# A change to a kernel

A Trainium2 kernel in Tile for eight cores. Each change is traced through the code before it is run; then its result is given, and at the end why.

## The inputs

From the reference program:

~~~python
kernel_name = 'mk_adj_preln_d2_adj_256_b15b07'
~~~

The reference program's inputs, by name, type and shape, before any split over the cores:

~~~text
x: bfloat16 [64, 256, 256]
adj: bfloat16 [64, 256, 256]
L0_gnn_w_se: bfloat16 [3, 256]
L0_gnn_b_se: bfloat16 [3]
L0_gnn_conv1_w: bfloat16 [256, 256, 1]
L0_gnn_bn1_g: bfloat16 [256]
L0_gnn_bn1_b: bfloat16 [256]
L0_gnn_bn1_m: bfloat16 [256]
L0_gnn_bn1_v: bfloat16 [256]
L0_gnn_conv2_w: bfloat16 [256, 256, 17]
L0_gnn_bn2_g: bfloat16 [256]
L0_gnn_bn2_b: bfloat16 [256]
L0_gnn_bn2_m: bfloat16 [256]
L0_gnn_bn2_v: bfloat16 [256]
L0_gnn_w_msg: bfloat16 [256, 256]
L0_gnn_b_msg: bfloat16 [256]
L0_gnn_w_ih: bfloat16 [768, 512]
L0_gnn_b_ih: bfloat16 [768]
L0_gnn_w_hh: bfloat16 [768, 256]
L0_gnn_b_hh: bfloat16 [768]
L1_gnn_weight: bfloat16 [512, 256]
L1_gnn_bias: bfloat16 [256]
~~~

## The kernel

This version passes the check below.

~~~python
import contextlib
from concourse import mybir, bass
from concourse.libnrt import PhysicalAddress, get_dma_mask_from_physical, logical_to_physical_core_id
AF = mybir.ActivationFunctionType
ALU = mybir.AluOpType
BF = mybir.dt.bfloat16
F32 = mybir.dt.float32
EPS = 1e-5
ARMS = 512
GROUPS = [list(range(8))]
O_W2, O_SL, O_IH, O_HH, O_US, O_X, O_D, O_E, O_UG, O_XC = 0, 4352, 0, 6144, 9472, 16640, 25344, 36224, 46016, 103360
def input_shard_spec():
    sh = ("core_a", "core_b", "hbm")
    return {"x": (sh, None, None), "adj": (sh, None, None), "L0_gnn_conv2_w": ("core_a", "hbm", None)}
def send_to_rank0(tc, cc, sem, dst, src):
    for arm in tc.SwitchCoreId([mybir.EngineType.Pool], n=ARMS):
        rank = arm.logical % 8
        to = logical_to_physical_core_id(arm.logical - rank, arm.node_id_4)
        pa = PhysicalAddress.from_phys(to, node_id=arm.node_id_4)
        cc.remote_dma(dst[:, rank], src, remote_sem=sem, pid=pa.pnc, routing_id=pa.rid,
                      dma_engine_mask=get_dma_mask_from_physical(arm.pa.phys, to))
        if rank == 0:
            peers = [logical_to_physical_core_id(arm.logical + r, arm.node_id_4) for r in range(8)]
            total = sum(bin(get_dma_mask_from_physical(p, to)).count("1") for p in peers)
            cc.wait_inc(sem, total, acquire=[dst])
class Stream:
    def __init__(self, gen, t0, t1, work, after=(), lag=0.0):
        self.gen, self.t0, self.t1, self.work = gen, t0, t1, work
        self.after, self.lag = after, lag
        self.spent = self.ready = 0.0
        self.end = None
    def due(self):
        return self.t0 + (self.t1 - self.t0) * self.spent / self.work
    def start(self):
        if any(a.end is None for a in self.after):
            return None
        return max([self.ready] + [a.end + self.lag for a in self.after])
def schedule(streams):
    now = 0.0
    live = list(streams)
    while live:
        starts = [(st.start(), st) for st in live]
        starts = [(t, st) for t, st in starts if t is not None]
        now = max(now, min(t for t, _ in starts))
        st = min((x for t, x in starts if t <= now), key=lambda x: x.due())
        try:
            cost, delay = next(st.gen)
            now += cost
            st.spent += cost
            st.ready = now + delay
        except StopIteration:
            st.end = max(st.ready, 0.0)
            live.remove(st)
def chain(*gs):
    for g in gs:
        yield from g
def drain(g):
    for _ in g:
        pass
def kernel(tc, ins, outs):
    nc = tc.nc
    x, adj, out = ins["x"], ins["adj"], outs[0]
    NS = 8
    NP = NS // 2
    U = 34
    L = 8 * U
    sub, add, mult = ALU.subtract, ALU.add, ALU.mult
    PE = mybir.EngineType.PE
    with contextlib.ExitStack() as stack:
        cst = stack.enter_context(tc.sbuf_pool(name="cst", bufs=1))
        wk = stack.enter_context(tc.sbuf_pool(name="wk", bufs=2))
        ps = stack.enter_context(tc.psum_pool(name="ps", bufs=1))
        ov = stack.enter_context(tc.sbuf_pool(name="ov", bufs=1))
        def mmt(name="mm"):
            return ps.tile([128, 512], F32, name=name, tag="mm", bufs=6)
        def tpt(name="tp"):
            return ps.tile([128, 1024], BF, name=name, tag="tp", bufs=2)
        idn = cst.tile([128, 128], BF, name="idn")
        mhalf = cst.tile([128, 4], F32, name="mhalf")
        x_sb = cst.tile([128, 16, 256], BF, name="x_sb")
        xr = x[:, :, :].rearrange("b (t p) d -> p (b t) d", p=128)
        ar = adj[:, :, :].rearrange("b (t p) d -> p (b t) d", p=128)
        w2 = ov.tile([128, 128, 17], BF, name="w2", offset=O_W2)
        vec = cst.tile([128, 32], BF, name="vec")
        vrow = {}
        for nm in ("bn1_v", "bn2_v", "bn1_g", "bn2_g", "bn1_m", "bn2_m", "bn1_b", "bn2_b", "b_ih", "b_hh"):
            vrow[nm] = 2 * len(vrow) if nm != "b_hh" else 22
        row = 28
        def vload(eng, nm):
            src = ins["L0_gnn_" + nm]
            n = src.shape[0] // 128
            eng.dma_start(out=vec[:, vrow[nm]:vrow[nm] + n], in_=src[:].rearrange("(r p) -> p r", p=128))
        w1 = cst.tile([128, 2, 256], BF, name="w1")
        wse = cst.tile([128, 256], BF, name="wse")
        bse = cst.tile([128, 3], BF, name="bse")
        wm = cst.tile([128, 2, 256], BF, name="wm")
        adj_sb = ov.tile([128, NP, 4, 256], BF, name="adj_sb", offset=O_XC)
        bmb = cst.tile([128, 256], BF, name="bmb")
        brow = cst.tile([128, 256], BF, name="brow")
        wih = ov.tile([128, 6, 512], BF, name="wih", offset=O_IH)
        whh = ov.tile([128, 6, 256], BF, name="whh", offset=O_HH)
        wl1 = cst.tile([128, 4, 256], BF, name="wl1")
        SLR = [ov.tile([128, 1280], BF, name="SLR%d" % h, offset=(O_SL, O_XC + 4096)[h]) for h in range(2)]
        SL = [t[:, 0:1024].rearrange("p (s t m) -> p s t m", s=4, t=2) for t in SLR]
        SR = [t[:, 1024:1280].rearrange("p (t s c) -> p t s c", t=2, s=4) for t in SLR]
        def xload(eng, a, b):
            eng.dma_start(out=x_sb[:, a:b, :], in_=xr[:, a:b, :])
        xload(nc.sync, 0, 4)
        vload(nc.scalar, "bn2_v")
        vload(nc.sync, "bn1_v")
        vload(nc.scalar, "bn2_g")
        xload(nc.sync, 4, 8)
        nc.scalar.dma_start(out=w1[:], in_=ins["L0_gnn_conv1_w"][:, :, :].rearrange("(t p) i k -> p t (i k)", p=128))
        nc.sync.dma_start(out=w2[:], in_=ins["L0_gnn_conv2_w"][:, :, :])
        vload(nc.scalar, "bn1_g")
        xload(nc.sync, 8, 16)
        for p in range(0, NP, 2):
            nc.sync.dma_start(out=adj_sb[:, p:p + 2].rearrange("p a t d -> p (a t) d"), in_=ar[:, 4 * p:4 * p + 8, :])
        nc.gpsimd.memset(idn[:], 0.0)
        nc.gpsimd.affine_select(out=idn[:], in_=idn[:], compare_op=ALU.not_equal, fill=1.0, base=0,
                                pattern=[[-1, 128]], channel_multiplier=1)
        nc.gpsimd.memset(mhalf[:], -0.5)
        nc.gpsimd.memset(wse[:], 0.0)
        nc.vector.memset(brow[:], 0.0)
        vload(nc.scalar, "b_ih")
        vload(nc.scalar, "b_hh")
        nc.scalar.dma_start(out=wse[0:3, :], in_=ins["L0_gnn_w_se"][:, :])
        for nm in ("bn1_m", "bn1_b", "bn2_m", "bn2_b"):
            vload(nc.gpsimd, nm)
        nc.scalar.dma_start(out=bse[:], in_=ins["L0_gnn_b_se"][:].unsqueeze(0).to_broadcast([128, 3]))
        nc.sync.dma_start(out=wm[:], in_=ins["L0_gnn_w_msg"][:, :].rearrange("(t p) i -> p t i", p=128))
        nc.sync.dma_start(out=bmb[:], in_=ins["L0_gnn_b_msg"][:].unsqueeze(0).to_broadcast([128, 256]))
        nc.sync.dma_start(out=brow[0:1, :], in_=ins["L1_gnn_bias"][:].unsqueeze(0))
        nc.vector.memset(SLR[0][:], 0.0)
        def late_loads():
            yield
            nc.sync.dma_start(out=wih[:], in_=ins["L0_gnn_w_ih"][:, :].rearrange("(t p) i -> p t i", p=128))
            nc.sync.dma_start(out=whh[:], in_=ins["L0_gnn_w_hh"][:, :].rearrange("(t p) i -> p t i", p=128))
            nc.sync.dma_start(out=wl1[:], in_=ins["L1_gnn_weight"][:, :].rearrange("(t p) i -> p t i", p=128))
        X = [ov.tile([128, 2, 4, L], BF, name="X%d" % h, offset=O_X + 4352 * h) for h in range(2)]
        D = ov.tile([128, 2, 10, L], BF, name="D", offset=O_D)
        E = ov.tile([128, 2, 9, L], BF, name="E", offset=O_E)
        e0 = cst.tile([128, 128], BF, name="e0")
        def diag(h):
            v = SLR[h][:, 0:1152].rearrange("p (s x) -> p s x", x=288)
            return v[:, :, 0:256].rearrange("p s (t m) -> p s t m", t=2)
        def ones(h):
            nc.gpsimd.memset(diag(h)[:, :, :, 9:11], 1.0)
            nc.gpsimd.memset(SR[h][:, :, :, 11:13], 1.0)
        def fills():
            for h in range(2):
                xv = X[h][:].rearrange("p e q (r u) -> p (e q r) u", u=U)
                nc.gpsimd.memset(xv[:, :, 0:1], 0.0)
                nc.gpsimd.memset(xv[:, :, U - 1:U], 0.0)
                if h == 0:
                    ones(0)
                yield
            nc.gpsimd.memset(e0[:], 0.0)
            nc.gpsimd.memset(e0[0:1, :], 1.0)
            yield
        P1 = tc.manual_schedule(engines={PE, mybir.EngineType.SP, mybir.EngineType.DVE, mybir.EngineType.Pool, mybir.EngineType.Activation})
        P1.__enter__()
        bnv = cst.tile([128, 4], F32, name="bnv")
        sc = cst.tile([128, 4], F32, name="sc")
        bi = cst.tile([128, 4], F32, name="bi")
        sco = cst.tile([128, 1], F32, name="sco")
        vT = cst.tile([128, 32], F32, name="vT")
        brz = cst.tile([128, 4], F32, name="brz")
        bih, bhh = vrow["b_ih"], vrow["b_hh"]
        pid = nc.vector.partition_id()
        spid = nc.sync.snap(nc.sync.partition_id())
        g8 = nc.vector.snap((pid % 4 // 2) * 8)
        ot = nc.vector.snap(pid // 4)
        def vectors():
            nc.vector.tensor_scalar(bnv[:], vec[:, 0:4], EPS, None, op0=add)
            nc.gpsimd.tensor_tensor(bnv[:], bnv[:], mhalf[:], op=ALU.pow)
            yield
            nc.vector.tensor_tensor(sc[:], bnv[:], vec[:, 4:8], op=mult)
            nc.vector.tensor_copy(sco[:], sc[:, bass.ds(ot + 2, 1)])
            yield
            nc.vector.tensor_tensor(bi[:], sc[:], vec[:, 8:12], op=mult)
            nc.vector.tensor_tensor(bi[:], vec[:, 12:16], bi[:], op=sub)
            yield
            nc.vector.tensor_copy(vT[:, bih:28], vec[:, bih:28])
            nc.vector.tensor_tensor(brz[:], vec[:, bih:bih + 4], vec[:, bhh:bhh + 4], op=add)
            yield
        US = ov.tile([128, 28, 128], BF, name="US", offset=O_US)
        CUT = (0, 3, 9, 19, 28)
        UG = [ov.tile([128, 8, 128 * (b - a)], BF, name="UG%d" % q, offset=O_UG + 2048 * a) for q, (a, b) in enumerate(zip(CUT, CUT[1:]))]
        SLOT = (16, 19, 22, 25, 9, 3, 6, 12, 0, 15)
        def cweights():
            w2c = wk.tile([128, 128, 8], BF, name="w2c", tag="gT")
            w2t = wk.tile([128, 128], BF, name="w2t", tag="pb")
            nc.vector.tensor_scalar(w2c[:], w2[:, :, bass.ds(g8, 8)], sco[:, 0:1], None, op0=mult)
            nc.vector.tensor_scalar(w2t[:], w2[:, :, 16], sco[:, 0:1], None, op0=mult)
            yield
            tp = tpt()
            for k in range(8):
                nc.tensor.transpose(tp[:, k * 128:(k + 1) * 128], w2c[:, :, k], idn[:])
            nc.scalar.activation(US[:, 16:28].rearrange("p (k x) o -> p x k o", x=3)[:, 0:2],
                                 tp[:].rearrange("p (x k o) -> p x k o", x=2, k=4), AF.Copy)
            tp = tpt()
            nc.tensor.transpose(tp[:, 0:128], w2t[:], idn[:])
            yield
            c6 = US[:, 16:28].rearrange("p (a x) o -> p a x o", x=6)
            c3 = US[:, 0:15].rearrange("p (a x) o -> p a x o", x=3)
            ctx = tc.collective(replica_groups=GROUPS, shared_outs=[u[:] for u in UG], sems=4, alternate_barrier_sems=True)
            cc = ctx.__enter__()
            def send(q):
                a, b = CUT[q], CUT[q + 1]
                cc.remote_dma_broadcast_einops(UG[q][:], US[:, a:b].rearrange("p k o -> p (k o)"),
                                               remote_sem=cc.sems[q], repeat="R p f -> S p R f")
            nc.vector.tensor_tensor(c3[:, 1:3, 0:2], US[:, 16:22].rearrange("p (a x) o -> p a x o", x=3)[:, :, 0:2],
                                    US[:, 22:28].rearrange("p (a x) o -> p a x o", x=3)[:, :, 0:2], op=add)
            nc.vector.tensor_tensor(US[:, 0:2], US[:, 3:5], US[:, 6:8], op=add)
            nc.vector.tensor_tensor(c3[:, 0:3, 2], c3[:, 0:3, 0], c3[:, 0:3, 1], op=add)
            send(0)
            yield
            send(1)
            nc.vector.tensor_copy(US[:, 15], tp[:, 0:128])
            nc.vector.tensor_tensor(c3[:, 3:5, 0:2], c6[:, :, 0:2], c6[:, :, 3:5], op=add)
            nc.vector.tensor_tensor(c3[:, 3:5, 2], c3[:, 3:5, 0], c3[:, 3:5, 1], op=add)
            t3 = US[:, 16:28].rearrange("p (a x) o -> p a x o", x=3)
            nc.vector.tensor_tensor(t3[:, :, 2], t3[:, :, 0], t3[:, :, 1], op=add)
            send(2)
            send(3)
            for q in range(4):
                cc.wait_inc(cc.sems[q], 16, acquire=[UG[q][:]])
            ctx.__exit__(None, None, None)
            yield
        def wmat(m, x, v, i, o):
            sl = SLOT[m] + x
            q = max(j for j in range(4) if CUT[j] <= sl)
            c = (sl - CUT[q]) * 128
            return UG[q][:, 4 * o + 2 * v + i, c:c + 128]
        def copy(eng, o, i):
            if eng is nc.scalar:
                nc.scalar.activation(o, i, AF.Copy)
            else:
                nc.vector.tensor_copy(o, i)
        def wtrans(dst, src, nk, no, engs):
            for k0 in range(nk):
                tp = tpt()
                for o in range(no):
                    nc.tensor.transpose(tp[:, o * 128:(o + 1) * 128], src[:, o, k0 * 128:(k0 + 1) * 128], idn[:])
                copy(engs[k0 % len(engs)], dst[:, k0, :], tp[:, 0:no * 128])
                yield 0.066 * no, 0.2
        w1T = cst.tile([128, 2, 256], BF, name="w1T")
        wmT = cst.tile([128, 2, 256], BF, name="wmT")
        wsT = cst.tile([128, 2, 4], BF, name="wsT")
        wihT = cst.tile([128, 4, 768], BF, name="wihT")
        whhT = cst.tile([128, 2, 768], BF, name="whhT")
        def ln_stats(src, t0, nt):
            g = ln_steps(src, t0, nt)
            next(g)
            return next(g)
        def ln_steps(src, t0, nt):
            st = wk.tile([128, 4, 6], F32, name="st")
            mv = wk.tile([128, 4, 2], F32, name="mv")
            rs = wk.tile([128, 4], F32, name="rs")
            for t in range(nt // 2):
                nc.vector.bn_stats(st[:, t, :], src[:, t0 + t, :])
            yield
            for t in range(nt // 2, nt):
                nc.vector.bn_stats(st[:, t, :], src[:, t0 + t, :])
            for t in range(nt):
                nc.vector.bn_aggr(mv[:, t, :], st[:, t, :])
            nc.vector.tensor_scalar(rs[:, 0:nt], mv[:, 0:nt, 1], EPS, None, op0=add)
            nc.gpsimd.tensor_tensor(rs[:, 0:nt], rs[:, 0:nt], mhalf[:, 0:nt], op=ALU.pow)
            yield mv, rs
        def ln_apply(src, dst, t0, nt, mv, rs, pool_tiles=(), act_tiles=()):
            if pool_tiles or act_tiles:
                nm = wk.tile([128, 4], F32, name="nm")
                nc.vector.scalar_tensor_tensor(nm[:, 0:nt], mv[:, 0:nt, 0], -1.0, rs[:, 0:nt], op0=mult, op1=mult)
            for t in range(nt):
                if t in pool_tiles:
                    nc.gpsimd.tensor_scalar(dst[:, t, :], src[:, t0 + t, :], rs[:, t:t + 1], nm[:, t:t + 1],
                                            op0=mult, op1=add)
                elif t in act_tiles:
                    nc.scalar.activation(dst[:, t, :], src[:, t0 + t, :], AF.Identity, scale=rs[:, t:t + 1], bias=nm[:, t:t + 1])
                else:
                    nc.vector.tensor_scalar(dst[:, t, :], src[:, t0 + t, :], mv[:, t, 0:1], rs[:, t:t + 1], op0=sub, op1=mult)
        hT = [cst.tile([128, 2, 1024], BF, name="hT%d" % h) for h in range(2)]
        def head(p):
            lg = ln_steps(x_sb, 4 * p, 4)
            next(lg)
            if p == 1:
                yield
            mv, rs = next(lg)
            yield
            xn = wk.tile([128, 4, 256], BF, name="xn", tag="f32")
            ln_apply(x_sb, xn, 4 * p, 4, mv, rs, pool_tiles=(3,), act_tiles=(2,))
            yield
            tp = tpt()
            for i in range(2):
                for t in range(4):
                    nc.tensor.transpose(tp[:, i * 512 + t * 128:i * 512 + (t + 1) * 128], xn[:, t, i * 128:(i + 1) * 128], idn[:])
            if p == 1:
                nc.vector.tensor_scalar(hT[p // 2][:, :, (p % 2) * 512:(p % 2 + 1) * 512], tp[:].rearrange("p (i n) -> p i n", i=2), 0.0, None, op0=ALU.max)
            else:
                nc.scalar.activation(hT[p // 2][:, :, (p % 2) * 512:(p % 2 + 1) * 512], tp[:].rearrange("p (i n) -> p i n", i=2), AF.Relu)
            yield 0.5, 1.3
            for o in range(2):
                acc = mmt()
                for k in range(2):
                    nc.tensor.matmul(acc[:], w1T[:, k, o * 128:(o + 1) * 128], hT[p // 2][:, k, (p % 2) * 512:(p % 2 + 1) * 512],
                                     start=(k == 0), stop=(k == 1))
                s0 = 2 * (p % 2)
                nc.scalar.activation(X[p // 2][:].rearrange("p e q (i s u) -> p (e q) i s u", i=2, s=4)[:, :, o, s0:s0 + 2, 1:33],
                                     acc[:].rearrange("p (s u r) -> p r s u", s=2, r=8), AF.Relu,
                                     bias=bi[:, o:o + 1], scale=sc[:, o:o + 1])
            yield 1.05, 1.5
        def xform(h):
            V, G = nc.vector, nc.gpsimd
            xt = X[h]
            def nx(t, a, n):
                f = t[:].rearrange("p e q n -> p (e q n)")[:, a * L + 1:(a + n) * L + 1]
                return f.rearrange("p (a n) -> p a n", a=n)
            def bc(ap, n):
                return ap.unsqueeze(1).to_broadcast([128, n, L])
            def tt(eng, o, a, b):
                eng.tensor_tensor(o, a, b, op=sub)
            def ee(eng, a, b):
                tt(eng, E[:, 0, a - 1:b - 1], D[:, 0, a:b], D[:, 1, a:b])
                n = (b - a) * L - 1
                de, do, eo = (t.rearrange("p a n -> p (a n)") for t in (D[:, 0], D[:, 1], E[:, 1]))
                tt(eng, eo[:, (a - 1) * L:(a - 1) * L + n], de[:, a * L + 1:a * L + 1 + n], do[:, a * L:a * L + n])
            tt(V, E[:, 0, 0], xt[:, 0, 3], xt[:, 1, 3])
            tt(V, E[:, 1, 0:1], nx(xt, 3, 1), xt[:, 1, 3:4])
            tt(G, D[:, :, 4], xt[:, :, 1], xt[:, :, 3])
            tt(V, D[:, :, 2], xt[:, :, 2], xt[:, :, 3])
            ee(V, 2, 3)
            yield
            tt(V, D[:, 0, 3:6:2], xt[:, 1, 0:2], bc(xt[:, 0, 3], 2))
            tt(V, D[:, 1, 3:6:2], nx(xt, 0, 2), bc(xt[:, 1, 3], 2))
            tt(G, D[:, :, 0], xt[:, :, 0], xt[:, :, 1])
            tt(G, D[:, :, 1], xt[:, :, 2], xt[:, :, 1])
            ee(V, 3, 6)
            yield
            tt(V, D[:, :, 6:8], D[:, :, 0:2], D[:, :, 2:4])
            tt(V, D[:, 0, 8:10], D[:, 1, 0:2], D[:, 0, 2:4])
            tt(V, D[:, 1, 8:10], nx(D, 0, 2), D[:, 1, 2:4])
            ee(V, 6, 10)
            yield
        adjT = cst.tile([128, NS, 2, 256], BF, name="adjT")
        xnT = [cst.tile([128, 2, 1024], BF, name="xnT%d" % h) for h in range(2)]
        SLT = cst.tile([128, NS, 2, 128], BF, name="SLT")
        SRT = cst.tile([128, 2, 256], BF, name="SRT")
        def sprep(h):
            if h == 1:
                nc.vector.memset(SLR[1][:], 0.0)
                ones(1)
                yield 0.0, 0.0
            sp = mmt("sp")
            for j in range(8):
                c = j * 128
                for k in range(2):
                    nc.tensor.matmul(sp[:, j * 4:j * 4 + 4], hT[h][:, k, c:c + 128], wsT[:, k, :],
                                     start=(j == 0 and k == 0), stop=(j == 7 and k == 1), skip_group_check=True)
            s32 = wk.tile([128, 8, 3], F32, name="s32")
            nc.vector.tensor_tensor(s32[:], sp[:, 0:32].rearrange("p (j c) -> p j c", c=4)[:, :, 0:3],
                                    bse[:].unsqueeze(1).to_broadcast([128, 8, 3]), op=add)
            hl = wk.tile([128, 8, 8], BF, name="hl")
            sq = wk.tile([128, 8, 3], F32, name="sq")
            nsq = wk.tile([128, 8], F32, name="nsq")
            nc.vector.tensor_copy(hl[:, :, 0:3], s32[:])
            nc.vector.tensor_tensor(hl[:, :, 3:6], s32[:], hl[:, :, 0:3], op=sub)
            nc.vector.tensor_tensor(sq[:], s32[:], s32[:], op=mult)
            nc.vector.tensor_reduce(nsq[:], sq[:], axis=mybir.AxisListType.X, op=add, negate=True)
            nc.vector.tensor_copy(hl[:, :, 6], nsq[:])
            nc.vector.tensor_tensor(hl[:, :, 7], nsq[:], hl[:, :, 6], op=sub)
            hv = hl[:].rearrange("p (s t) c -> p s t c", t=2)
            R = SR[h].rearrange("p t s c -> p s t c")
            Lt = diag(h)
            nc.gpsimd.tensor_copy(R[:, :, :, 0:6], hv[:, :, :, 0:6])
            nc.gpsimd.tensor_copy(R[:, :, :, 6:9], hv[:, :, :, 0:3])
            nc.gpsimd.tensor_copy(R[:, :, :, 9:11], hv[:, :, :, 6:8])
            nc.gpsimd.tensor_scalar(Lt[:, :, :, 0:3], hv[:, :, :, 0:3], 2.0, None, op0=mult)
            nc.gpsimd.tensor_scalar(Lt[:, :, :, 3:9], hv[:, :, :, 0:6], 2.0, None, op0=mult)
            nc.gpsimd.tensor_copy(Lt[:, :, :, 11:13], hv[:, :, :, 6:8])
            yield 0.45, 5.0
            tp = tpt()
            for t in range(2):
                nc.tensor.transpose(tp[:, t * 128:(t + 1) * 128], SR[h][:, t].rearrange("p s c -> p (s c)"), idn[:])
            nc.vector.tensor_copy(SRT[:, h, :], tp[:, 0:256])
            tp = tpt()
            for s in range(4):
                for t in range(2):
                    c = (s * 2 + t) * 128
                    nc.tensor.transpose(tp[:, c:c + 128], SL[h][:, s, t, :], idn[:])
            nc.vector.tensor_copy(SLT[:, 4 * h:4 * h + 4, :, :].rearrange("p s t m -> p (s t m)"), tp[:])
            yield 0.66, 1.2
        def adjt(p):
            tp = tpt()
            for s in range(2):
                for m in range(2):
                    for n in range(2):
                        c = s * 512 + m * 256 + n * 128
                        nc.tensor.transpose(tp[:, c:c + 128], adj_sb[:, p, s * 2 + n, m * 128:(m + 1) * 128], idn[:])
            copy(nc.scalar, adjT[:, 2 * p:2 * p + 2, :, :].rearrange("p s m n -> p (s m n)"), tp[:])
            yield 0.53, 1.2
        def mp(p):
            AT = wk.tile([128, 2, 2, 256], BF, name="AT", tag="gT")
            msg = wk.tile([128, 2, 2, 256], BF, name="msg", tag="h2")
            for s in range(2):
                b = 2 * p + s
                dp = mmt("dp")
                for m in range(2):
                    nc.tensor.matmul(dp[:, m * 256:(m + 1) * 256], SLT[:, b, m, :], SRT[:, b // 4, :],
                                     start=(m == 0), stop=(m == 1), skip_group_check=True)
                nc.scalar.activation(AT[:, s, :, :].rearrange("p m n -> p (m n)"), dp[:], AF.Exp)
                nc.vector.tensor_tensor(AT[:, s], AT[:, s], adjT[:, b], op=mult)
                mg = mmt("mg")
                for m in range(2):
                    o = mg[:, m * 256:(m + 1) * 256]
                    for k in range(2):
                        c = b % 4 * 256 + m * 128
                        nc.tensor.matmul(o, hT[b // 4][:, k, c:c + 128], wmT[:, k, :], start=(m == 0 and k == 0), stop=(m == 1 and k == 1),
                                         skip_group_check=True)
                nc.vector.tensor_tensor(msg[:, s], mg[:].rearrange("p (m d) -> p m d", m=2),
                                        bmb[:].unsqueeze(1).to_broadcast([128, 2, 256]), op=add)
                mf = msg[:, s].rearrange("p m d -> p (m d)")
                nc.vector.tensor_scalar(mf, mf, 0.0, None, op0=ALU.max)
                yield 0.8, 0.0 if s == 0 else 2.5
            for d in range(2):
                xp = mmt("xp")
                for s in range(2):
                    for m in range(2):
                        nc.tensor.matmul(xp[:, s * 256:(s + 1) * 256], msg[:, s, m, d * 128:(d + 1) * 128], AT[:, s, m, :],
                                         start=(s == 0 and m == 0), stop=(s == 1 and m == 1), skip_group_check=True)
                copy(nc.scalar, xnT[p // 2][:, d, (p % 2) * 512:(p % 2 + 1) * 512], xp[:])
            yield 1.05, 0.7
        xcT = [ov.tile([128, 2, 1024], BF, name="xcT%d" % h, offset=O_XC + 4096 * h) for h in range(2)]
        def conv(h):
            xv = X[h][:].rearrange("p e q (i s u) -> p e q i s u", i=2, s=4)
            dv = D[:].rearrange("p e a (i s u) -> p e a i s u", i=2, s=4)
            evv = E[:].rearrange("p e a (i s u) -> p e a i s u", i=2, s=4)
            VI = [(v, i) for v in range(2) for i in range(2)]
            def shared(m, j):
                acc = mmt()
                odd = xv[:, 1, 3] if j == 0 else dv[:, 1, j + 1]
                for o in range(2):
                    for n, (v, i) in enumerate(VI):
                        nc.tensor.matmul(acc[:, o * 128:(o + 1) * 128], wmat(m, 2, v, i, o), odd[:, i, :, v:v + 32],
                                         start=(o == 0 and n == 0), stop=(o == 1 and n == 3), skip_group_check=True)
                return acc[:, 0:256]
            def comp(m, j, tap16=False):
                acc = mmt()
                for o in range(2):
                    for e in range(2):
                        for n, (v, i) in enumerate(VI):
                            nc.tensor.matmul(acc[:, o * 256 + e * 128:o * 256 + (e + 1) * 128], wmat(m, e, v, i, o), evv[:, e, j, i, :, v:v + 32],
                                             start=(o == 0 and e == 0 and n == 0), stop=(not tap16 and o == 1 and e == 1 and n == 3),
                                             skip_group_check=True)
                    if tap16:
                        for i in range(2):
                            nc.tensor.matmul(acc[:, o * 256:(o + 1) * 256], wmat(9, 0, 0, i, o), xv[:, :, m, i, :, 2:34].rearrange("p e s u -> p e s u"),
                                             start=False, stop=(o == 1 and i == 1), skip_group_check=True)
                    if o == 0:
                        yield 0.53 + 0.26 * tap16, 0.0
                return acc
            def s2(t):
                return t.rearrange("p (o n) -> p o n", o=2)
            def small(name):
                return wk.tile([128, 256], BF, name=name, bufs=1)
            e11 = wk.tile([128, 256], F32, name="e11", bufs=1)
            nc.scalar.activation(e11[:], shared(8, 0), AF.Copy)
            p11 = yield from comp(8, 0)
            s11 = wk.tile([128, 512], F32, name="s11", tag="f32")
            for o in range(2):
                nc.scalar.activation(s11[:, o * 256:(o + 1) * 256], p11[:, o * 256:(o + 1) * 256], AF.Identity, bias=bi[:, 2 + o:3 + o])
            yield 1.1, 0.0
            z, ea = [], []
            for m, j in ((5, 1), (6, 2)):
                t = small("ea%d" % j)
                nc.vector.tensor_tensor(t[:], shared(m, j), e11[:], op=add)
                ea.append(t)
                p = yield from comp(m, j)
                t = wk.tile([128, 512], BF, name="z%d" % j, bufs=1)
                nc.vector.tensor_tensor(t[:], p[:], s11[:], op=add)
                z.append(t)
                yield 1.1, 0.0
            hv = hT[h][:].rearrange("p o (n e q) -> p o q e n", e=2, q=4)
            ws, ec = [], []
            for m, j in ((4, 3), (7, 4)):
                ed = shared(m, j)
                for k in range(2):
                    t = small("ec%d" % (2 * (j - 3) + k))
                    nc.vector.tensor_tensor(t[:], ed, ea[k][:], op=add)
                    ec.append(t)
                p = yield from comp(m, j)
                sx = wk.tile([128, 512], BF, name="sx", bufs=2)
                nc.scalar.activation(sx[:], p[:], AF.Copy)
                for k in range(2):
                    w = wk.tile([128, 512], BF, name="w", bufs=4)
                    nc.gpsimd.tensor_tensor(w[:].rearrange("p (o e n) -> p o e n", o=2, e=2), sx[:].rearrange("p (o e n) -> p o e n", o=2, e=2),
                                            hv[:, :, 2 * (j - 3) + k], op=add)
                    nc.vector.tensor_tensor(w[:], w[:], z[k][:], op=add)
                    ws.append(w)
                yield 1.1, 0.0
            for c in range(4):
                ed = shared(c, 5 + c)
                w, t = ws[c], ec[c]
                nc.vector.tensor_tensor(t[:], ed, t[:], op=add)
                wv = w[:].rearrange("p (o e n) -> p o e n", o=2, e=2)
                nc.vector.tensor_tensor(wv, wv, s2(t[:]).unsqueeze(2).to_broadcast([128, 2, 2, 128]), op=add)
                acc = yield from comp(c, 5 + c, True)
                y = wk.tile([128, 512], BF, name="y")
                nc.vector.tensor_tensor(y[:], acc[:], w[:], op=add)
                nc.scalar.activation(xcT[h][:].rearrange("p o (n e q) -> p q o e n", e=2, q=4)[:, c],
                                     y[:].rearrange("p (o e n) -> p o e n", o=2, e=2), AF.Relu)
                yield 1.33, 0.0
        every = [ov.tile([128, 8, 512], BF, name="ev%d" % b, offset=8192 * b) for b in range(NS)]
        GT = {}
        CC = {}
        def cc_of(g):
            if g not in CC:
                if g - 1 in CC:
                    CC[g - 1][0].__exit__(None, None, None)
                ctx = tc.collective(replica_groups=GROUPS, shared_outs=[e[:] for e in every[GRP[g][0]:GRP[g][1]]], sems=GRP[g][1] - GRP[g][0],
                                    alternate_barrier_sems=True)
                CC[g] = (ctx, ctx.__enter__())
            return CC[g][1]
        GRP = ((0, 2), (2, 8))
        def gates(grp):
            w = 256 * len(grp)
            h = grp[0] // 4
            N = slice(grp[0] % 4 * 256, grp[0] % 4 * 256 + w)
            hp = [(whhT, k, hT[h][:, k, N]) for k in range(2)]
            xnp_ = [(wihT, 2 + k, xnT[h][:, k, N]) for k in range(2)]
            xcp = [(wihT, k, xcT[h][:, k, N]) for k in range(2)]
            gT = wk.tile([128, 2, 512], BF, name="gT")
            for j, b in enumerate(grp):
                GT[b] = (gT, j)
            def gate(c0, parts):
                acc = mmt()
                n = len(parts)
                for j, (wt, kt, rhs) in enumerate(parts):
                    nc.tensor.matmul(acc[:, 0:w], wt[:, kt, c0:c0 + 128], rhs, start=(j == 0), stop=(j == n - 1))
                return acc[:, 0:w]
            def tmp(name, dt=BF, tag=None):
                return wk.tile([128, 512], dt, name=name, tag=tag or name)[:, 0:w]
            for o in range(2):
                pr = gate(o * 128, hp + xnp_ + xcp)
                r = tmp("r")
                nc.scalar.activation(r, pr, AF.Sigmoid, bias=brz[:, o:o + 1])
                yield 1.58 * len(grp) / 2, 0.0
                pg = gate(512 + o * 128, hp)
                q = tmp("q")
                nc.vector.scalar_tensor_tensor(q, pg, vT[:, bhh + 4 + o:bhh + 5 + o], r, op0=add, op1=mult)
                pn = gate(512 + o * 128, xnp_ + xcp)
                npre = tmp("npre", F32, "f32")
                nc.vector.tensor_tensor(npre, pn, q, op=add)
                nn = tmp("nn")
                nc.scalar.activation(nn, npre, AF.Tanh, bias=vT[:, bih + 4 + o:bih + 5 + o])
                yield 1.58 * len(grp) / 2, 0.0
                pz = gate(256 + o * 128, hp + xnp_ + xcp)
                z = tmp("z", tag="r")
                nc.scalar.activation(z, pz, AF.Sigmoid, bias=brz[:, 2 + o:3 + o])
                d = tmp("d", tag="q")
                ee = nc.gpsimd if h == 0 else nc.vector
                ee.tensor_tensor(d, hT[h][:, o, N], nn, op=sub)
                ee.tensor_tensor(d, d, z, op=mult)
                ee.tensor_tensor(gT[:, o, 0:w], d, nn, op=add)
                yield 1.58 * len(grp) / 2, 0.0 if o == 0 else 3.0 if len(grp) == 2 else 2.4
        def post(b):
            gT, j = GT[b]
            g = 0 if b < GRP[0][1] else 1
            cc = cc_of(g)
            sem = cc.sems[b - GRP[g][0]]
            tp = tpt()
            for t in range(2):
                for o in range(2):
                    nc.tensor.transpose(tp[:, t * 256 + o * 128:t * 256 + (o + 1) * 128],
                                        gT[:, o, j * 256 + t * 128:j * 256 + (t + 1) * 128], idn[:])
            x1 = wk.tile([128, 2, 256], BF, name="x1", bufs=4)
            nc.vector.tensor_tensor(x1[:], tp[:, 0:512].rearrange("p (t d) -> p t d", t=2), x_sb[:, 2 * b:2 * b + 2, :], op=add)
            xn = wk.tile([128, 2, 256], BF, name="xn2", tag="y")
            ln_apply(x1, xn, 0, 2, *ln_stats(x1, 0, 2))
            yield 0.26, 4.8
            tp = tpt()
            for i in range(2):
                for t in range(2):
                    nc.tensor.transpose(tp[:, i * 256 + t * 128:i * 256 + (t + 1) * 128], xn[:, t, i * 128:(i + 1) * 128], idn[:])
            h2 = wk.tile([128, 2, 256], BF, name="h2", bufs=2, tag="h2s")
            nc.scalar.activation(h2[:].rearrange("p i n -> p (i n)"), tp[:, 0:512], AF.Relu)
            yield 0.26, 1.0
            pp = mmt()
            for m in range(2):
                for k in range(2):
                    nc.tensor.matmul(pp[:, m * 256:(m + 1) * 256], h2[:, k, m * 128:(m + 1) * 128],
                                     wl1[:, 2 + k, :], start=(m == 0 and k == 0), stop=(m == 1 and k == 1), skip_group_check=True)
            pb = wk.tile([128, 2, 256], BF, name="pb")
            nc.scalar.activation(pb[:].rearrange("p m f -> p (m f)"), pp[:], AF.Copy)
            po = mmt()
            for n in range(2):
                o = po[:, n * 256:(n + 1) * 256]
                nc.tensor.matmul(o, e0[:], brow[:], start=(n == 0), stop=False, skip_group_check=True)
                for k in range(2):
                    nc.tensor.matmul(o, h2[:, k, n * 128:(n + 1) * 128], wl1[:, k, :], start=False, stop=False, skip_group_check=True)
            yield 1.31, 0.0
            for n in range(2):
                o = po[:, n * 256:(n + 1) * 256]
                for m in range(2):
                    nc.tensor.matmul(o, adjT[:, b, m, n * 128:(n + 1) * 128], pb[:, m, :], start=False,
                                     stop=(n == 1 and m == 1), skip_group_check=True)
            res = wk.tile([128, 512], BF, name="res", bufs=3)
            nc.vector.scalar_tensor_tensor(res[:], po[:], 0.0, x1[:].rearrange("p t d -> p (t d)"), op0=ALU.max, op1=add)
            ev = every[b]
            send_to_rank0(tc, cc, sem, ev[:], res[:])
            dst = out[:, :, :].rearrange("(r b) (t p) d -> p r b t d", r=8, p=128)[:, :, b]
            with tc.If(spid == 0):
                for t in range(2):
                    nc.sync.dma_start(out=dst[:, :, t], in_=ev[:, :, t * 256:(t + 1) * 256])
            yield 0.53, 0.0
        def wst():
            tp = tpt()
            for k in range(2):
                nc.tensor.transpose(tp[:, k * 128:(k + 1) * 128], wse[:, k * 128:(k + 1) * 128], idn[:])
            nc.vector.tensor_copy(wsT[:], tp[:, 0:256].rearrange("p (k c) -> p k c", k=2)[:, :, 0:4])
            yield 0.2, 0.4
        def xformb():
            drain(xform(1))
            yield 0.0, 0.0
        v, cw, h0, h1 = vectors(), cweights(), head(0), head(1)
        tr = wtrans(w1T, w1, 2, 2, [nc.scalar])
        tw_ = wtrans(wmT, wm, 2, 2, [nc.scalar])
        h2_, h3_ = head(2), head(3)
        fl, ws_, xf, ca, sp0 = fills(), wst(), xform(0), conv(0), sprep(0)
        next(v)
        next(h0)
        next(v)
        drain(tr)
        next(h1)
        next(h0)
        next(cw)
        next(fl)
        next(h1)
        next(h0)
        next(cw)
        next(h1)
        next(v)
        next(cw)
        next(h0)
        next(h1)
        next(cw)
        next(h1)
        drain(fl)
        drain(v)
        drain(ws_)
        next(xf)
        next(sp0)
        for _ in range(2):
            next(ca)
        drain(tw_)
        drain(chain(adjt(0), adjt(1)))
        next(xf)
        next(h2_)
        for _ in range(2):
            next(ca)
        next(sp0)
        next(h2_)
        drain(chain(adjt(2), adjt(3)))
        for _ in range(2):
            next(ca)
        next(h2_)
        next(xf)
        drain(late_loads())
        next(h3_)
        next(h3_)
        P1.__exit__(None, None, None)
        stack.enter_context(tc.manual_schedule(engines={PE}))
        S = Stream
        def pause(t):
            yield 0.0, t
        cA = S(ca, 1, 18, 13.0)
        pre = S(chain(h2_, pause(3.5), h3_), 0, 6, 3)
        m0 = S(mp(0), 0, 8, 2.65)
        m1 = S(mp(1), 2, 10, 2.65)
        preB = S(sprep(1), 6, 10, 1.1, [pre])
        xB = S(xformb(), 18, 18, 1, [pre, cA])
        m2 = S(mp(2), 16, 22, 2.65, [pre, preB])
        m3 = S(mp(3), 17, 23, 2.65, [pre, preB])
        w = S(chain(pause(12.0), wtrans(whhT, whh, 2, 6, [nc.scalar]), wtrans(wihT, wih, 4, 6, [nc.scalar])), 18, 22, 2.4)
        cB = S(conv(1), 26, 57, 18.5, [cA, xB], 6.0)
        ph2 = [cA, m0, m1, m2, m3, w]
        g0 = S(gates([0, 1]), 22, 38, 9.5, ph2, 1.5)
        g1 = S(gates([2, 3]), 40, 60, 9.5, [g0])
        p = [S(post(0), 40, 42, 2.4, [g0]), S(post(1), 42, 44, 2.4, [g0])]
        p += [S(post(2), 200, 201, 2.4, [g1, *p]), S(post(3), 202, 203, 2.4, [g1, *p])]
        g2 = S(gates([4, 5]), 86, 96, 9.5, [cB, g1, m2, m3, *p[:2]], 1.5)
        g3 = S(gates([6]), 96, 101, 4.75, [g2])
        g4 = S(gates([7]), 101, 106, 4.75, [g3])
        p += [S(post(4), 95, 98, 2.4, [g2, *p[:2]]), S(post(5), 96, 144, 2.4, [g2, *p[:2]])]
        p += [S(post(6), 98, 144, 2.4, [g3, *p[:2]])]
        p += [S(post(7), 98, 100, 2.4, [g4, *p[:2]])]
        schedule([pre, m0, m1, cA, xB, preB, m2, m3, w, cB, g0, g1, g2, g3, g4, *p])
        CC[1][0].__exit__(None, None, None)
~~~

## The check

Each version is built for the chip and then run in the instruction-level simulator with its race detector on. The run must end, and the outputs must be finite and agree with the reference within bounds. A version can fail by a data race, a semaphore race, a deadlock, NaN or inf, wrong values, a read of memory that it has not written, or a refusal by the build. The simulator fills memory that was never written with NaN and refuses most reads of bytes that still belong to an earlier tile. Tile gives a tile its slot at its first write; tiles of one tag take their slots in the order in which the code first writes them, while other ready work may be reordered; a deadlock over slots is found when the kernel is built.

## Change 1, to the kernel above

~~~diff
--- before.py
+++ after.py
@@ -558,11 +558,11 @@
                 z = tmp("z", tag="r")
                 nc.scalar.activation(z, pz, AF.Sigmoid, bias=brz[:, 2 + o:3 + o])
                 d = tmp("d", tag="q")
-                ee = nc.gpsimd if h == 0 else nc.vector
+                ee = nc.gpsimd if grp[0] == 0 else nc.vector
                 ee.tensor_tensor(d, hT[h][:, o, N], nn, op=sub)
                 ee.tensor_tensor(d, d, z, op=mult)
                 ee.tensor_tensor(gT[:, o, 0:w], d, nn, op=add)
-                yield 1.58 * len(grp) / 2, 0.0 if o == 0 else 3.0 if len(grp) == 2 else 2.4
+                yield 1.58 * len(grp) / 2, 0.0 if o == 0 else 6.0 if grp[0] == 0 else 3.0 if len(grp) == 2 else 2.4
         def post(b):
             gT, j = GT[b]
             g = 0 if b < GRP[0][1] else 1
@@ -687,8 +687,8 @@
         g0 = S(gates([0, 1]), 22, 38, 9.5, ph2, 1.5)
         g1 = S(gates([2, 3]), 40, 60, 9.5, [g0])
         p = [S(post(0), 40, 42, 2.4, [g0]), S(post(1), 42, 44, 2.4, [g0])]
-        p += [S(post(2), 200, 201, 2.4, [g1, *p]), S(post(3), 202, 203, 2.4, [g1, *p])]
-        g2 = S(gates([4, 5]), 86, 96, 9.5, [cB, g1, m2, m3, *p[:2]], 1.5)
+        p += [S(post(2), 87, 91, 2.4, [g1, *p]), S(post(3), 90, 94, 2.4, [g1, *p])]
+        g2 = S(gates([4, 5]), 86, 96, 9.5, [cB, g1, m2, m3, *p[:2]], -2.5)
         g3 = S(gates([6]), 96, 101, 4.75, [g2])
         g4 = S(gates([7]), 101, 106, 4.75, [g3])
         p += [S(post(4), 95, 98, 2.4, [g2, *p[:2]]), S(post(5), 96, 144, 2.4, [g2, *p[:2]])]
~~~

### Trace

1. The diff.
- Hunk 1a: `ee` becomes `nc.gpsimd if grp[0] == 0 else nc.vector`. Three tensor ops per `o` are affected, on `d` (tag "q"), `hT`, `nn`, `z` (tag "r") and `gT`.
- Hunk 1b: the last yield of g0 gives delay 6.0. This number goes only to `schedule`.
- Hunk 2a: post(2) and post(3) get dues 87..91 and 90..94 instead of 200 and 202. Their emission moves; touched are tags x1, y, h2s, pb, res, st/mv/rs, PSUM tags tp and mm, and `cc_of(1)`.
- Hunk 2b: the lag of g2 goes from 1.5 to -2.5.

2. Hunk 1a. Group [0,1] has `grp[0] == 0`: Pool, as before. Group [2,3] has h=0 and `grp[0] == 2`: Pool before, Vector now. Groups 4, 6 and 7 stay on Vector. Operands are `[128, 512]` bf16 SBUF slices, all starting at partition 0. The Trainium skill (VectorE page) warns of two SBUF inputs starting in different quadrants; these share quadrant 0. No operand is in PSUM. Chained ops d, d*z, +nn get their waits from Tile, since they go through tiles. Legal, and the arithmetic is the same.

3. Hunk 1b. `st.ready = now + delay`, and at StopIteration `st.end = max(st.ready, 0.0)`. So g0 ends 3 units later, delaying g1 and posts 0 and 1. Does this let something be emitted before its producer? `after` still holds: post(0) and g1 wait for g0 to have an end. Meanwhile cB, whose yields all carry delay 0, fills the gap. Only order among independent streams moves.

4. Negative lag: can g2 be emitted before conv(1) has written xcT? `start` returns None while `any(a.end is None ...)`, so cB, g1, m2, m3 and posts 0 and 1 must have run to StopIteration in Python. The lag only lowers the time afterwards. The reads of `xcT[1]` follow its writes in emission, so Tile orders them. Closed by `if any(a.end is None for a in self.after): return None`.

5. Order by hand. cB spends 5*1.63 + 4*2.12 = 16.63, so its last due is 26 + 31*16.63/18.5 = 53.9. g1 before its sixth step has spent 7.9, due 56.6, so cB ends before that step if both are live. g1 then waits 3.0 and ends at T. From T:
- g2 s1 (due 86), to 1.58, due 87.66.
- post(2) s1, to 1.84, ready at 6.64.
- g2 s2, to 3.42; g2 s3, to 5.00, due 90.99.
- post(3) s1 (due 90), to 5.26, ready at 10.06.
- g2 s4, to 6.84; post(2) s2, to 7.10; g2 s5, to 8.68; post(2) s3, s4, to 10.52.
- post(3) s2, to 10.78; g2 s6, to 12.36; post(3) s3, s4.
Then g2 ends, and g3 and posts 4, 5 follow.

6. Does tag "gT" (2 slots) deadlock, now that g2 starts before post(2)? g0 and g1 hold the two slots. g2 takes g0's, whose readers are posts 0 and 1, already complete through `*p[:2]`. g3 takes g1's, read by the first-step transposes of posts 2 and 3, emitted within g2. So the PE order places those releases before g3. No cycle.

7. Tag "x1" has 4 slots: posts 0..3 take the first four, posts 4 and 5 reuse those of 0 and 1, and post 6 needs that of post 2, freed by its `res`. Post(2) ends at 10.52, before post(6) can start (`[g3, ...]`). h2s, y and pb have 2 slots and their readers come in the same or next step.

8. PSUM: `po` lives from step 3 to step 4. For post(2) these are adjacent, likewise for post(3). mm has 6 buffers, a gate step takes at most two, and each is drained by ScalarE or Vector. In the streams of `schedule`, tp tiles are drained within their own step. No hold across a blocked PE instruction appears.

9. `cc_of(1)` is called at post(2). It exits CC[0], which posts 0 and 1 must have used: both lists `[g1, *p]` are evaluated while p holds only those two. every[2..7] spans 16384..65536, over the last slot of US and over X, D, E and UG. Is conv(1) emitted before? post(2) lacks cB in `after`, yet cB is always ready once begun, with due below 57 against 87. Should g1 finish early, cB is still chosen first, so all reads of X, D, E and UG come earlier. Sends go in the same order on every core, each block with its own `cc.sems[b - GRP[g][0]]`, so no semaphore is shared between blocks.

10. Forecast: no fault found. The riskiest new access is the opening of the second collective over conv buffers at post(2); it is closed by cB's due (at most 53.9) always beating 87. Next is g2's early start, closed by the `end is None` test. The change should pass as a timing adjustment, with remaining risk in the builder's slot handling.

Verdict before the run: it passes the check (chance of passing: 88 in 100).

### Result

The version passed the check.

## Why change 1 passed

A near version deadlocked:

~~~text
concourse.bass_interp.DeadlockException: Deadlock detected!
Tile xn2_2933 (needed by I-2943, InstTensorScalarPtr from kernel.py::282) is waiting for a slot of tag 'y' of pool 'wk' (bufs=2); all of that tag's slots are held by xn2_2895, xn2_2914.
If the tiles on a line above must be live at the same time, raise bufs= for their tag or give some of them another tag.
Core 0, ins I-2972, InstTensorScalarPtr from kernel.py::282 deadlocked waiting for instruction I-2943, InstTensorScalarPtr from kernel.py::282 to start in instruction I-2972
[cut]
~~~

From that version to this one:

~~~diff
--- before.py
+++ after.py
@@ -688,5 +688,5 @@
         g1 = S(gates([2, 3]), 40, 60, 9.5, [g0])
         p = [S(post(0), 40, 42, 2.4, [g0]), S(post(1), 42, 44, 2.4, [g0])]
-        p += [S(post(2), 200, 201, 2.4, [g1, *p]), S(post(3), 202, 203, 2.4, [g1, *p])]
+        p += [S(post(2), 87, 91, 2.4, [g1, *p]), S(post(3), 90, 94, 2.4, [g1, *p])]
         g2 = S(gates([4, 5]), 86, 96, 9.5, [cB, g1, m2, m3, *p[:2]], -2.5)
         g3 = S(gates([6]), 96, 101, 4.75, [g2])
~~~

The fragile place is tag "y" of pool `wk`, with two slots: each post's first step writes an `xn2` tile there, and only the transposes of its second step release it. PE is under `manual_schedule`, so its emission order is fixed.

With posts 2 and 3 due at 200 and 202 and lag -2.5, g2 (due 86) goes first at g1's end. Counted from g1's end, g2's sixth step ends at 9.48 and g2 ends at 12.48; posts 2 and 3 run their first steps in that closing 3.0 delay, from 9.48 to 10.00, and are not ready again before 14.54. When g2 ends, posts 4 and 5 (due 95 and 96) start, and post 4's second step precedes post 2's on PE. PE would then need the third `xn2`, whose slot waits for transposes later on PE. The message fits: `xn2_2933` waits, with `xn2_2895` and `xn2_2914` holding both slots. The message does not name the posts; their numbers come from recounting `schedule`.

`S(post(2), 87, 91, ...)` and `S(post(3), 90, 94, ...)` prevent this. Counted from g1's end, post 2's second step ends at 7.10 and post 3's at 10.78, before g2's last step ends at 12.36. Posts 4 and 5 wait for g2, so both slots are released earlier on PE. The original kernel kept dues 200 and 202, but its lag 1.5 let both first steps run before g2, so both second steps fell in g2's closing delay, before posts 4 and 5 could start. The slot rule comes from the message and the description of the check; the order comes from `schedule`.

On a chip. No chip run of this version is shown, and a pass in the simulator leaves that open.

The trace in hindsight. Step 5 decided it: its timeline recounts correctly and puts the second steps of posts 2 and 3 before g2 ends. The trace did not use that timeline for the tag that mattered. Step 7 closes "y" with "their readers come in the same or next step", which is true but does not show that on PE the next step precedes the transposes of a third `xn2`; the near version has the same adjacency and deadlocks. Step 10 named the second collective and g2's early start as the risks, so the real danger, the dues of posts 2 and 3 against posts 4 and 5, was missed. The pass settles the doubt left about slot handling for this order.

To carry over. When due times or lags of streams feeding a manually ordered PE change, list the first writes of each shared tag and check that the PE reads releasing the old tiles are emitted before any PE read of the tile that needs their slot.
